# A change to a kernel

A Trainium2 kernel in raw Bass. Each change is traced through the code before it is run; then its result is given, and at the end why.

## The inputs

From the reference program:

~~~python
kernel_name = 'mk_gnn_ffn_d1_gnn_r64_a4e554'
~~~

The reference program's inputs, by name, type and shape:

~~~text
x: float32 [10000, 768]
src: int32 [5000]
dst: int32 [5000]
L0_gnn_W1: float32 [768, 768]
L0_gnn_a_src1: float32 [8, 96]
L0_gnn_a_dst1: float32 [8, 96]
L0_gnn_b1: float32 [768]
L0_gnn_W2: float32 [768, 768]
L0_gnn_a_src2: float32 [1, 768]
L0_gnn_a_dst2: float32 [1, 768]
L0_gnn_b2: float32 [768]
L0_ffn_gate_w: float32 [768, 8]
L0_ffn_w1: float32 [8, 768, 48]
L0_ffn_b1: float32 [8, 1, 48]
L0_ffn_w2: float32 [8, 48, 768]
L0_ffn_b2: float32 [8, 1, 768]
~~~

## The kernel

This version passes the check below. Parts that the changes do not touch are left out, as marked.

~~~python
from contextlib import ExitStack
import concourse.bass as bass
from concourse import mybir
ALU = mybir.AluOpType
ACT = mybir.ActivationFunctionType
AX = mybir.AxisListType
F32 = mybir.dt.float32
F32R = mybir.dt.float32r
BF16 = mybir.dt.bfloat16
I32 = mybir.dt.int32
P = 128
N, D = 10000, 768
E = 5000
KC = D // P
HEADS, HC = 8, 96
HR = P // HEADS
GE = 512
TG = GE // P
ET = -(-E // P)
EP = ET * P
EG = EP // GE
NG = -(-N // GE)
EXPERTS, HID = 8, 48
FH = EXPERTS * HID
FC = FH // P
HB = 80
HALF = D // 2
RW = D + 1
SLOPE = 0.2
# ... lines 30 to 32 left out
def wait(eng, sem, value):
    if isinstance(value, int) and value <= 0:
        return
    eng.wait_ge(sem, value)
# ... lines 37 to 42 left out
    def sb(self, name, shape, dt=F32):
        return self.ctx.enter_context(self.nc.sbuf_tensor(self.phase + name, shape, dt))
    def ps(self, name, shape=(P, 512), dt=F32):
        return self.ctx.enter_context(self.nc.psum_tensor(self.phase + name, list(shape), dt))
    def sem(self, name):
        self.made.append(self.ctx.enter_context(self.nc.semaphore(self.phase + name)))
        return self.made[-1]
# ... lines 50 to 63 left out
    s["ident"] = k.sb("ident", [P, P])
# ... lines 65 to 70 left out
    s["headmap"] = k.sb("headmap", [HEADS, P])
# ... lines 72 to 87 left out
        w2raw = k.sb("w2raw", [P, KC, D])
# ... lines 89 to 96 left out
        before = k.sb("before", [P, 2 * P])
        rows_before = k.sb("rows_before", [HB, HB])
        ones = k.sb("ones", [HB, P])
# ... lines 100 to 102 left out
        first = k.sb("first", [HB, P])
# ... lines 104 to 119 left out
        masks = k.sb("masks", [ET, 2, P])
# ... lines 121 to 127 left out
            k.sem("s_" + n) for n in ("key", "col", "w1", "av", "w2", "b", "iota", "prep", "dve", "oh", "sorted", "row",
                                      "rowst", "win", "maskst", "pn", "prod", "red", "split", "id", "vec", "hm", "edge",
                                      "onehot", "count", "node", "total", "off", "first", "run", "table", "got", "read",
                                      "last", "tri", "own")]
# ... lines 132 to 355 left out
def softmax_steps(dve, b, sem, g, np_, mask, mask_in, x_read):
    def first():
        dve.wait_ge(*mask_in)
        dve.wait_ge(sem["e_out"], g + 1)
        if sem["carry"](g):
            wait(dve, sem["z"], g)
            dve.tensor_copy(b["m"][:, 0:1], b["m"][:, GE:GE + 1])
        dve.scalar_tensor_tensor(b["e"][:], b["e"][:], SLOPE, b["e"][:], ALU.mult, ALU.max).then_inc(sem["lrelu"], 1)
        dve.wait_ge(sem["lrelu"], g + 1)
        dve.tensor_tensor_scan(b["m"][:, 1:GE + 1], mask[:, 0, :], b["e"][:], b["m"][:, 0:1],
                               ALU.min, ALU.max).then_inc(sem["m"], 1)
        dve.wait_ge(sem["m"], g + 1)
        wait(dve, *x_read)
        dve.tensor_tensor(b["x"][:, 1, :], b["e"][:], b["m"][:, 1:GE + 1], ALU.subtract)
        dve.tensor_tensor(b["x"][:, 0, :], b["m"][:, 0:GE], b["m"][:, 1:GE + 1], ALU.subtract).then_inc(sem["diff"], 1)
        dve.wait_ge(sem["diff"], g + 1)
        dve.scalar_tensor_tensor(b["x"][:, 0, :], b["x"][:, 0, :], 0.0, mask[:, 1, :], ALU.min,
                                 ALU.add).then_inc(sem["x"], 1)
    def second():
        dve.wait_ge(sem["exp"], g + 1)
        if sem["carry"](g):
            dve.tensor_copy(b["z"][:, 0:1], b["z"][:, GE:GE + 1]).then_inc(sem["zc"], 1)
            dve.wait_ge(sem["zc"], g)
        dve.tensor_tensor_scan(b["z"][:, 1:GE + 1], b["x"][:, 0, :], b["x"][:, 1, :], b["z"][:, 0:1],
                               ALU.mult, ALU.add).then_inc(sem["z"], 1)
        dve.wait_ge(sem["z"], g + 1)
        dve.tensor_tensor(b["x"][:, 0, :], b["x"][:, 0, :], b["z"][:, 0:GE], ALU.mult)
        dve.tensor_scalar(b["r"][:], b["z"][:, 1:GE + 1], 1e-16, None, ALU.add).then_inc(sem["zz"], 1)
        dve.wait_ge(sem["zz"], g + 1)
        dve.reciprocal(b["r"][:], b["r"][:]).then_inc(sem["rz"], 1)
        dve.wait_ge(sem["rz"], g + 1)
        dve.tensor_tensor(b["x"][:], b["x"][:], b["r"][:].unsqueeze(1).broadcast_to([np_, 2, GE]),
                          ALU.mult).then_inc(sem["ab"], 1)
    return first, second
def softmax_kit(k, np_):
    b = {"m": k.sb("run_max", [np_, GE + 1]), "z": k.sb("run_sum", [np_, GE + 1]), "e": k.sb("logit", [np_, GE]),
         "x": k.sb("expo", [np_, 2, GE]), "r": k.sb("rcp", [np_, GE])}
    sem = {n: k.sem("s_sm_" + n) for n in ("e_out", "lrelu", "m", "diff", "x", "exp", "zc", "z", "zz", "rz", "ab")}
    return b, sem
def gat_layer_1(nc, a, d, s):
    with ExitStack() as ctx:
        k = Kit(nc, ctx, "a_")
        xt = k.sb("xt", [P, 2, 2, KC, GE], F32R)
        xd = k.sb("xd", [P, 2, KC, 2 * P], F32R)
        raw = k.sb("raw", [P, 8, D])
        msg = k.sb("msg", [P, 2, GE])
        agg = k.sb("agg", [P, 2, GE])
# ... lines 403 to 405 left out
        rows = k.sb("rows", [P, 2, TG, P])
        ab = k.sb("ab", [P, 2, 2, GE])
        carry = k.sb("carry", [P, KC])
        mask = k.sb("mask", [HEADS, 2, 2, GE])
        b, sem = softmax_kit(k, HEADS)
# ... lines 411 to 422 left out
        T = [k.ps("p_t0"), k.ps("p_t1")]
        H = [k.ps("p_h0"), k.ps("p_h1")]
        LG, EX, AS, RO = k.ps("p_lg"), k.ps("p_ex"), k.ps("p_as"), k.ps("p_ro")
        raw_in, st, mask_in = k.sems("s_raw", 8), k.sems("s_st", 2), k.sems("s_mask", 2)
# ... lines 427 to 429 left out
            k.sem("s_" + n) for n in ("pos_ready", "passed_p", "passed_v", "pos_in", "staged", "stat", "mvr", "vv",
                                      "pw", "ln", "normed", "turned", "hi_out", "lo_out", "dlog", "lg_done",
                                      "ab_ex", "ab_out", "h_done", "msg_done", "agg_done", "car", "neg_done",
                                      "elu_done", "g_done", "tail_done", "rows_out", "as_done", "as_out", "st_as",
                                      "dflt", "init")]
        sem["carry"] = lambda g: not (isinstance(g, int) and g == 0)
# ... lines 436 to 445 left out
        def _(pool):
# ... lines 447 to 452 left out
            def gather(G, u):
                for j in (2 * u, 2 * u + 1):
                    q = 8 * G + j
                    wait(pool, turned, 2 * q - 14)
                    pool.tensor_copy(stage[:, j:j + 1], s["gidx"][:, bass.ds(q, 1)]).then_inc(staged, 1)
                    carried_wait(pool, passed_p, staged, q + 1)
                    pool.indirect_dma_start(raw[:, j, :], None, a["x"],
                                            bass.IndirectOffsetOnAxis(ap=stage[:, j:j + 1], axis=0)).then_inc(raw_in[j], 16)
                    pool.indirect_dma_start(pstage[:, j:j + 1], None, d["node_pos"],
                                            bass.IndirectOffsetOnAxis(ap=stage[:, j:j + 1], axis=0)).then_inc(pos_in, 16)
# ... lines 463 to 515 left out
                wait(sp, sem["ab"], g - 1)
# ... lines 517 to 554 left out
        def _(act):
            def normalise(G, u):
                r = 4 * G + u
                act.wait_ge(ln, r + 1)
                for n in range(2):
                    act.activation(raw[:, 2 * u + n, :], raw[:, 2 * u + n, :], ACT.Identity,
                                   bias=nmr[:, u % 2, n:n + 1], scale=rstd[:, u % 2, n:n + 1]).then_inc(normed, 1)
            def high(G, W, j):
                q = 8 * G + j
                if j in (0, 1):
                    wait(act, dlog, 2 * G)
                elif j in (2, 3):
                    act.wait_ge(dlog, 2 * G + 1)
                else:
                    wait(act, h_done, 6 * G - 6)
                for h in range(2):
                    act.wait_ge(turned, 2 * q + h + 1)
                    if j < 4:
                        out = xd[:, 0, 3 * h:3 * h + 3, (j % 2) * P:(j % 2 + 1) * P]
                    else:
                        out = xt[:, W, 0, 3 * h:3 * h + 3, (j - 4) * P:(j - 3) * P]
                    act.activation(out, T[h][:, 0:3 * P].rearrange("p (k j) -> p k j", k=3), ACT.Copy).then_inc(hi_out, 1)
            def logit_copy(G):
                act.wait_ge(lg_done, G + 1)
                wait(act, sem["ab"], G)
                act.activation(b["e"][:], LG[0:HEADS, :], ACT.Copy).then_inc(sem["e_out"], 1)
# ... lines 581 to 583 left out
            def ab_copy(g, w):
                wait(act, agg_done, 6 * g - 6)
                act.wait_ge(ab_ex, 2 * g + 1)
                act.activation(ab[:, w, 0, :], EX[:], ACT.Copy).then_inc(ab_out, 1)
                act.wait_ge(ab_ex, 2 * g + 2)
                act.activation(ab[:, w, 1, :], LG[:], ACT.Copy).then_inc(ab_out, 1)
# ... lines 590 to 654 left out
        def _(dve):
# ... lines 656 to 668 left out
            def low(G, W, j):
                q = 8 * G + j
                for h in range(2):
                    dve.wait_ge(hi_out, 2 * q + h + 1)
                    if j < 4:
                        v = xd[:, :, 3 * h:3 * h + 3, (j % 2) * P:(j % 2 + 1) * P]
                    else:
                        v = xt[:, W, :, 3 * h:3 * h + 3, (j - 4) * P:(j - 3) * P]
                    dve.tensor_tensor(v[:, 1], T[h][:, 0:3 * P].rearrange("p (k j) -> p k j", k=3), v[:, 0].bitcast(F32),
                                      ALU.subtract).then_inc(lo_out, 1)
            def scan_chunk(g, w, m):
                c = 6 * g + m
                if m == 0:
                    dve.wait_ge(ab_out, 2 * g + 2)
                dve.wait_ge(h_done, c + 1)
                dve.tensor_tensor(msg[:, m % 2, :], H[m % 2][:], ab[:, w, 1, :], ALU.mult).then_inc(msg_done, 1)
                wait(dve, elu_done, c - 1)
                wait(dve, pos_ready, c - 1)
                dve.wait_ge(msg_done, c + 1)
                dve.tensor_tensor_scan(agg[:, m % 2, :], ab[:, w, 0, :], msg[:, m % 2, :], carry[:, m:m + 1],
                                       ALU.mult, ALU.add).then_inc(agg_done, 1)
                dve.wait_ge(agg_done, c + 1)
                dve.tensor_copy(carry[:, m:m + 1], agg[:, m % 2, GE - 1:GE]).then_inc(car, 1)
                wait(dve, g_done, c - 1)
                dve.tensor_scalar(pos_part[:, m % 2, :], agg[:, m % 2, :], bm1[:, m:m + 1], -1.0, ALU.add,
                                  ALU.max).then_inc(pos_ready, 1)
            def softmax(G, W, loaded):
                return softmax_steps(dve, b, sem, G, HEADS, mask[:, W, :, :], (mask_in[W], loaded), (ab_ex, 2 * G))
            dve.wait_ge(init, 1)
            dve.tensor_scalar(bm1[:], s["b1col"][:], -1.0, None, ALU.add)
            dve.tensor_scalar(bdef[:, 1, :], s["b1col"][:], 0.0, None, ALU.min).then_inc(dflt, 1)
            dve.wait_ge(dflt, 2)
            dve.scalar_tensor_tensor(bdef[:, 0, :], bdef[:, 1, :], -1.0, bdef[:, 0, :], ALU.add, ALU.add).then_inc(dflt, 1)
            moments(0, 0)
            for u in range(4):
                if u < 3:
                    moments(0, u + 1)
                low(0, 0, 2 * u)
                low(0, 0, 2 * u + 1)
            first_, second_ = softmax(0, 0, 16)
            moments(1, 0)
            first_()
            moments(1, 1)
            second_()
            def body(g, w, nxt, chain):
                for m in range(6):
                    if nxt and 1 <= m <= 4:
                        low(g + 1, 1 - w, 2 * m - 1)
                    if nxt and m == 0:
                        low(g + 1, 1 - w, 0)
                    if nxt and m < 2:
                        moments(g + 1, m + 2)
                    if chain and m == 4:
                        moments(g + 2, 0)
                        moments(g + 2, 1)
                    if nxt and m == 4:
                        first_, second_ = softmax(g + 1, 1 - w, 8 * g + (24 if w else 16))
                        first_()
                    if nxt and 1 <= m < 4:
                        low(g + 1, 1 - w, 2 * m)
                    scan_chunk(g, w, m)
                    if nxt and m == 4:
                        second_()
            groups(dve, body)
        @block.tensor
        def _(pe):
            def turn(G, j):
                q = 8 * G + j
                pe.wait_ge(normed, q + 1)
                for h in range(2):
                    wait(pe, lo_out, 2 * q + h - 1)
                    for kk in range(3):
                        mm = pe.transpose(T[h][:, kk * P:(kk + 1) * P],
                                          raw[:, j, (3 * h + kk) * P:(3 * h + kk + 1) * P], s["ident"][:])
                    mm.then_inc(turned, 1)
            def passes(out, lhs, rhs, start, stop, lint=False):
                for i, (x, y) in enumerate(((0, 0), (1, 0), (0, 1))):
                    mm = pe.matmul(out, lhs(x), rhs(y), start=start and i == 0, stop=stop and i == 2, skip_group_check=lint)
                return mm
            def dst_logits(G, hh):
                pe.wait_ge(lo_out, 16 * G + 4 * hh + 4)
                if hh == 0:
                    wait(pe, ab_out, 2 * G)
                for kk in range(KC):
                    mm = passes(LG[0:HEADS, hh * 2 * P:(hh + 1) * 2 * P], lambda i: s["v1"][:, 1, i, kk, :],
                                lambda i: xd[:, i, kk, :], hh == 0 and kk == 0, False, True)
                mm.then_inc(dlog, 1)
            def src_logits(G, W):
                pe.wait_ge(lo_out, 16 * G + 16)
                for kk in range(KC):
                    mm = passes(LG[0:HEADS, :], lambda i: s["v1"][:, 0, i, kk, :], lambda i: xt[:, W, i, kk, :],
                                False, kk == KC - 1, True)
                mm.then_inc(lg_done, 1)
            def spread(g):
                pe.wait_ge(sem["ab"], g + 1)
                pe.matmul(EX[:], s["headmap"][:], b["x"][:, 0, :], start=True, stop=True).then_inc(ab_ex, 1)
                pe.matmul(LG[:], s["headmap"][:], b["x"][:, 1, :], start=True, stop=True).then_inc(ab_ex, 1)
            def products(g, w, m, part):
                c = 6 * g + m
                if part == 0:
                    wait(pe, msg_done, c - 1)
                for kk in (range(0, 3), range(3, KC))[part]:
                    mm = passes(H[m % 2][:], lambda i: s["w1s"][:, i, kk, m * P:(m + 1) * P],
                                lambda i: xt[:, w, i, kk, :], kk == 0, kk == KC - 1, True)
                if part == 1:
                    mm.then_inc(h_done, 1)
            def tail(g, m):
# ... lines 776 to 780 left out
                for t in range(TG):
                    mm = pe.matmul(AS[:, 2 * t:2 * t + 2], g1[:, m % 2, t * P:(t + 1) * P], s["v2"][:, m, :], start=(m == 0 and t == 0),
                                   stop=(m == 5), skip_group_check=True)
                if m == 5:
                    mm.then_inc(as_done, 1)
                for t in range(TG):
                    mm = pe.transpose(RO[:, t * P:(t + 1) * P], g1[:, m % 2, t * P:(t + 1) * P], s["ident"][:])
                mm.then_inc(tail_done, 1)
            pe.wait_ge(dflt, 3)
            for m in range(KC):
                mm = pe.matmul(AS[0:1, 0:2], bdef[:, 0, m:m + 1], s["v2"][:, m, :], start=(m == 0), stop=(m == KC - 1))
            mm.then_inc(dflt, 1)
            pe.wait_ge(dflt, 5)
            for j in range(8):
                turn(0, j)
                if j in (1, 3):
                    dst_logits(0, j // 2)
            src_logits(0, 0)
            def body(g, w, nxt, chain):
                for m in range(6):
                    products(g, w, m, 0)
                    if nxt and m in (1, 2):
                        dst_logits(g + 1, m - 1)
                    if nxt and m < 4:
                        turn(g + 1, 2 * m)
                    if nxt and m == 4:
                        src_logits(g + 1, 1 - w)
                    products(g, w, m, 1)
                    if m == 0:
                        spread(g)
                    if m >= 2:
                        tail(g, m - 2)
                    elif not (isinstance(g, int) and g == 0):
                        tail(g - 1, m + 4)
                    if nxt and m < 4:
                        turn(g + 1, 2 * m + 1)
            groups(pe, body)
            tail(EG - 1, 4)
            tail(EG - 1, 5)
def gat_layer_2(nc, a, d, s):
    with ExitStack() as ctx:
        k = Kit(nc, ctx, "b_")
# ... lines 823 to 836 stand in the diff
        w2s = k.sb("w2s", [P, 2, KC, D], F32R)
        weights = k.sb("weights", [P, KC, D])
        w1raw = weights[:, 0:FC, :].rearrange("p m n -> p (m n)").rearrange("p (k h u) -> p k h u", h=EXPERTS, u=HID)
        w2raw = weights[:, FC:2 * FC, :]
        T = [k.ps("p_t0"), k.ps("p_t1")]
# ... lines 842 to 851 stand in the diff
            with eng.Fori(0, (EG - 4) // 2) as i:
                body(2 * i + 1, 1, True, True)
                body(2 * i + 2, 0, True, True)
            body(EG - 3, (EG - 3) % 2, True, True)
            body(EG - 2, EG % 2, True, False)
# ... lines 857 to 865 stand in the diff
                carried_wait(pool, passed_p, staged, g + 1)
                for j in range(TG):
                    pool.indirect_dma_start(dlog[:, w, j:j + 1], None, d["dst_logit"],
# ... lines 869 to 915 stand in the diff
                             a["L0_gnn_W2"][h * HC:(h + 1) * HC, :].rearrange("(m r) n -> r m n", r=HR)).then_inc(w2_in, 16)
            mask_load(1, 1)
            sp.dma_start(bias[:], a["L0_gnn_b2"].partition_broadcast(P)).then_inc(bias_in, 16)
            sp.dma_start(d["layer2"][EP, :], a["L0_gnn_b2"]).then_inc(dflt, 16)
            sp.wait_ge(w2_lo, 1)
            for h in range(EXPERTS):
                sp.dma_start(w1raw[:, :, h, :], a["L0_ffn_w1"][h].rearrange("(k p) u -> p k u", p=P)).then_inc(ffn_in, 16)
                sp.dma_start(w2raw[h * HR:(h + 1) * HR, :, :],
                             a["L0_ffn_w2"][h].rearrange("(m r) n -> r m n", r=HR)).then_inc(ffn_in, 16)
            def body(g, w, nxt, chain):
# ... lines 926 to 932 stand in the diff
                sp.wait_ge(st[w], 16 * 2 * EG)
# ... lines 934 to 986 stand in the diff
                        act.activation(s["f1"][:, 0, kk, :].rearrange("p (m h r) -> p m h r", h=EXPERTS, r=HR),
                                       w1raw[:, kk, :, :].rearrange("p h (m r) -> p m h r", r=HR), ACT.Copy)
                    act.activation(s["f2"][:, 0, :, :], w2raw, ACT.Copy).then_inc(ffn_hi, 1)
            groups(act, body)
        @block.vector
        def _(dve):
# ... lines 993 to 1077 stand in the diff
                                       w2s[:, y, kk, h * HALF:(h + 1) * HALF], start=kk == 0 and i == 0,
# ... lines 1079 to 1102 stand in the diff
        k = Kit(nc, ctx, "f_")
        xt = k.sb("xt", [P, 2, 2, KC, GE], F32R)
        x1 = k.sb("x1", [P, 2, TG, D])
        raw = k.sb("raw", [P, TG, D])
        res = k.sb("res", [P, TG, D])
        hid = k.sb("hid", [P, FC, GE])
        hs = k.sb("hs", [P, 2, FC, GE], F32R)
        stage = k.sb("stage", [P, 2, TG], I32)
        stats = k.sb("stats", [P, 2, 2, 2, 6])
        mv = k.sb("mv", [P, 2, 2, 2])
        rstd = k.sb("rstd", [P, 2, 2])
        nmr = k.sb("nmr", [P, 2, 2])
        ln_const = k.sb("ln_const", [P, 6])
        b1 = k.sb("b1", [P, FC])
        graw = k.sb("graw", [P, KC, EXPERTS])
        gate = k.sb("gate", [P, KC, 2, EXPERTS], F32R)
        sel = k.sb("sel", [2 * EXPERTS, EXPERTS])
        b2raw = k.sb("b2raw", [96, D])
        b2s = k.sb("b2s", [96, D], F32R)
        spread_f = k.sb("spread_f", [96, P])
        spread_w = k.sb("spread_w", [96, P], F32R)
        cpad = k.sb("cpad", [P, TG, 96])
        ct = k.sb("ct", [96, GE], F32R)
        lg16 = k.sb("lg16", [2 * EXPERTS, GE])
        lg = k.sb("lg", [P, TG, EXPERTS])
        top = k.sb("top", [P, TG, 8])
        top_i = k.sb("top_i", [P, TG, 8], mybir.dt.uint32)
        top_f = k.sb("top_f", [P, TG, 2])
        iota_i = k.sb("iota_i", [P, EXPERTS], I32)
        iota_f = k.sb("iota_f", [P, EXPERTS])
        gap = k.sb("gap", [P, TG])
        wgt = k.sb("wgt", [P, 2, TG])
        onehot = k.sb("onehot", [P, 2, TG, EXPERTS])
        comb = k.sb("comb", [P, TG, EXPERTS])
        comb_hi = k.sb("comb_hi", [P, TG, EXPERTS], F32R)
        T = [k.ps("p_t0"), k.ps("p_t1")]
        H = [k.ps("p_h0"), k.ps("p_h1")]
        R = k.ps("p_r")
        ROW = [k.ps(f"p_row{i}") for i in range(3)]
        raw_in, st = k.sems("s_raw", TG), k.sems("s_st", TG)
        x_in = [k.sems(f"s_x{w}_", TG) for w in range(2)]
        (passed_p, passed_v, staged, init, added, stat, mvr, vv, pw, ln, normed, turned, hi_out, lo_out, router_done, lg16_out,
         sums_done, dv, gap_done, tanh_done, comb_done, ct_done, ct_out, ce_done, h_done, gelu_done, scaled, hhi, hlo,
         unit_done, row_out, small_in, consts) = [
            k.sem("s_" + n) for n in ("passed_p", "passed_v", "staged", "init", "added", "stat", "mvr", "vv", "pw", "ln", "normed", "turned",
                                      "hi", "lo", "router", "lg16", "sums", "dv", "gap", "tanh", "comb", "ct", "ct_out",
                                      "ce", "h", "gelu", "scaled", "hhi", "hlo", "unit", "row", "small", "consts")]
# ... lines 1150 to 1157 left out
        def rows_of(g, t):
            if isinstance(g, int) and g == NG - 1:
                return bass.ds(N - GE + t * P, P)
            return bass.ds(g * GE + t * P, P)
        @block.sync
        def _(sp):
# ... lines 1164 to 1174 left out
            for n in (0, 2):
                sp.dma_start(spread_f[32 * n:32 * n + EXPERTS, :], s["headmap"][:]).then_inc(small_in, 16)
            for t in range(TG):
                load(1, 1, t)
            def body(g, w, more):
                if isinstance(g, int) and g == NG - 1:
                    for t in range(TG):
                        sp.wait_ge(st[t], 16 * (NG - 1))
                for t in range(TG):
                    sp.wait_ge(row_out, 8 * g + 2 * t + 2)
                    if more:
                        load(g + 2, w, t)
                    sp.dma_start(out[rows_of(g, t), :], res[:, t, :]).then_inc(st[t], 16)
# ... lines 1188 to 1192 left out
            for t in range(TG):
                sp.wait_ge(st[t], 16 * NG)
        @block.gpsimd
        def _(pool):
# ... lines 1197 to 1204 left out
            pool.affine_select(out=sel[:], in_=sel[:], compare_op=ALU.not_equal, fill=1.0, base=0,
                               pattern=[[-1, EXPERTS]], channel_multiplier=1).then_inc(init, 1)
            pool.wait_ge(init, 1)
            pool.affine_select(out=sel[:], in_=sel[:], compare_op=ALU.not_equal, fill=1.0, base=-EXPERTS,
                               pattern=[[-1, EXPERTS]], channel_multiplier=1).then_inc(init, 1)
            def group(G, W):
                wait(pool, ln, 2 * G)
                pool.tensor_copy(stage[:, W, :], s["pnode"][:, bass.ds(TG * G, TG)]).then_inc(staged, 1)
                def gather(tiles):
                    for t in tiles:
                        wait(pool, turned, 8 * G - 8 + 2 * t + 2)
                        carried_wait(pool, passed_p, staged, G + 1)
                        pool.indirect_dma_start(raw[:, t, :], None, d["layer2"],
                                                bass.IndirectOffsetOnAxis(ap=stage[:, W, t:t + 1], axis=0)).then_inc(raw_in[t], 16)
                start = isinstance(G, int) and G == 0
                gather(range(TG))
                for u in range(2):
                    r = 2 * G + u
                    for t in (2 * u, 2 * u + 1):
# ... lines 1224 to 1227 left out
                        pool.tensor_tensor(x1[:, W, t, :], x1[:, W, t, :], raw[:, t, :], ALU.add).then_inc(added, 1)
                    pool.wait_ge(mvr, r + 1)
                    pool.tensor_tensor(rstd[:, u, :], mv[:, u, :, 1], ln_const[:, 2:4], ALU.add)
                    pool.tensor_tensor(nmr[:, u, :], mv[:, u, :, 0], ln_const[:, 4:6], ALU.mult).then_inc(vv, 1)
# ... lines 1232 to 1234 left out
                    pool.tensor_tensor(nmr[:, u, :], nmr[:, u, :], rstd[:, u, :], ALU.mult).then_inc(ln, 1)
# ... lines 1236 to 1241 left out
        def _(act):
            def normalise(G, W, t):
                act.wait_ge(ln, 2 * G + t // 2 + 1)
                act.activation(raw[:, t, :], x1[:, W, t, :], ACT.Identity, bias=nmr[:, t // 2, t % 2:t % 2 + 1],
                               scale=rstd[:, t // 2, t % 2:t % 2 + 1]).then_inc(normed, 1)
            def high(G, W, h):
                act.wait_ge(turned, 8 * G + h + 1)
                wait(act, h_done, 3 * G - 3)
                act.activation(xt[:, W, 0, 3 * (h % 2):3 * (h % 2) + 3, (h // 2) * P:(h // 2 + 1) * P],
                               T[h % 2][:, 0:3 * P].rearrange("p (k j) -> p k j", k=3), ACT.Copy).then_inc(hi_out, 1)
# ... lines 1252 to 1305 left out
        def _(dve):
            def moments(G, W, u):
                r = 2 * G + u
                wait(dve, normed, 4 * G - 4 + 2 * u + 2)
                for n in range(2):
# ... lines 1311 to 1316 left out
                    for h in range(2):
                        ins = dve.bn_stats(stats[:, u, n, h, :], x1[:, W, t, h * HALF:(h + 1) * HALF])
# ... lines 1319 to 1322 left out
            def low(G, W, h):
                dve.wait_ge(hi_out, 8 * G + h + 1)
                v = xt[:, W, :, 3 * (h % 2):3 * (h % 2) + 3, (h // 2) * P:(h // 2 + 1) * P]
                dve.tensor_tensor(v[:, 1], T[h % 2][:, 0:3 * P].rearrange("p (k j) -> p k j", k=3), v[:, 0].bitcast(F32),
                                  ALU.subtract).then_inc(lo_out, 1)
            DV = 8
            def best_two(g):
# ... lines 1330 to 1337 left out
                for t in range(TG):
                    ins = dve.max(top[:, t, :], lg[:, t, :])
                step(ins)
                dve.tensor_tensor(gap[:], top[:, :, 0], top[:, :, 1], ALU.subtract).then_inc(gap_done, 1)
                for t in range(TG):
                    ins = dve.max_index(top_i[:, t, :], top[:, t, :], lg[:, t, :])
                step(ins)
                step(dve.tensor_copy(top_f[:], top_i[:, :, 0:2]))
                for j in range(2):
                    ins = dve.tensor_tensor(onehot[:, j, :, :], iota_f[:].unsqueeze(1).broadcast_to([P, TG, EXPERTS]),
# ... lines 1348 to 1365 left out
            def scale(g, m):
# ... lines 1367 to 1372 left out
            def residual(g, w, u):
# ... lines 1374 to 1377 left out
                cols = slice(h * HALF, (h + 1) * HALF)
# ... lines 1379 to 1416 left out
        def _(pe):
            def turn(G, h):
                t = h // 2
                pe.wait_ge(normed, 4 * G + t + 1)
                wait(pe, lo_out, 8 * G + h - 1)
                for kk in range(3):
                    mm = pe.transpose(T[h % 2][:, kk * P:(kk + 1) * P],
                                      raw[:, t, (3 * (h % 2) + kk) * P:(3 * (h % 2) + kk + 1) * P], s["ident"][:])
                mm.then_inc(turned, 1)
            def router(G, W):
                pe.wait_ge(lo_out, 8 * G + 8)
                wait(pe, scaled, 3 * G)
                for kk in range(KC):
                    pe.matmul(R[0:2 * EXPERTS, :], gate[:, kk, :, :].rearrange("p n e -> p (n e)"), xt[:, W, 0, kk, :],
                              start=kk == 0, stop=False, skip_group_check=True)
                    mm = pe.matmul(R[0:EXPERTS, :], gate[:, kk, 0, :], xt[:, W, 1, kk, :], start=False,
                                   stop=kk == KC - 1, skip_group_check=True)
                mm.then_inc(router_done, 1)
            def sums(g):
                pe.wait_ge(lg16_out, g + 1)
                for t in range(TG):
                    mm = pe.matmul(R[:, t * EXPERTS:(t + 1) * EXPERTS], lg16[:, t * P:(t + 1) * P], sel[:],
                                   start=True, stop=True, skip_group_check=True)
                mm.then_inc(sums_done, 1)
            def weights_turn(g):
                pe.wait_ge(comb_done, 3 * g + 3)
                for t in range(TG):
                    mm = pe.transpose(R[0:96, t * P:(t + 1) * P], cpad[:, t, :], s["ident"][:])
# ... lines 1445 to 1448 left out
            def hidden(g, w, m, part):
                if part == 0:
                    wait(pe, gelu_done, 3 * g + m - 1)
                for kk in (range(0, 3), range(3, KC))[part]:
                    for i, (x, y) in enumerate(((0, 0), (1, 0), (0, 1))):
                        mm = pe.matmul(H[(w + m) % 2][:], s["f1"][:, x, kk, m * P:(m + 1) * P], xt[:, w, y, kk, :],
# ... lines 1455 to 1457 left out
            def unit(g, u, chunks):
                t, h = u // 2, u % 2
                cols = slice(h * HALF, (h + 1) * HALF)
# ... lines 1461 to 1464 left out
                for m in chunks:
                    if u == 0:
                        pe.wait_ge(hlo, 3 * g + m + 1)
                    for i, (x, y) in enumerate(((0, 0), (1, 0), (0, 1))):
                        mm = pe.matmul(ROW[u % 3][:, 0:HALF], hs[:, x, m, t * P:(t + 1) * P], s["f2"][:, y, m, cols],
# ... lines 1470 to 1501 left out
def build(nc, *arrays):
# ... lines 1503 to 1505 left out
    d = {
        "sorted_dst": nc.dram_tensor("sorted_dst", (EP + 2, 1), F32, kind="Internal").ap(),
        "masks": nc.dram_tensor("edge_masks", (2, EP), F32, kind="Internal").ap(),
        "node_pos": nc.dram_tensor("node_pos", (HB * P, 1), I32, kind="Internal").ap(),
        "layer1": nc.dram_tensor("layer1", (EP + 1, RW), F32, kind="Internal").ap(),
        "dst_logit": nc.dram_tensor("dst_logit", (EP + 1, 1), F32, kind="Internal").ap(),
        "layer2": nc.dram_tensor("layer2", (EP + 1, D), F32, kind="Internal").ap(),
# ... lines 1513 to 1540 left out
~~~

## The check

Each version is built for the chip and then run in the instruction-level simulator with its race detector on. The run must end, and the outputs must be finite and agree with the reference within bounds. A version can fail by a data race, a semaphore race, a deadlock, NaN or inf, wrong values, a read of memory that it has not written, or a refusal by the build. The simulator fills memory that was never written with NaN and refuses most reads of bytes that still belong to an earlier tile.

## Change 1, to the kernel above

~~~diff
--- before.py
+++ after.py
@@ -823,14 +823,17 @@
         xt = k.sb("xt", [P, 2, 2, KC, GE], F32R)
         raw = k.sb("raw", [P, 2, TG, RW])
         dlog = k.sb("dlog", [P, 2, TG])
-        lcol = k.sb("lcol", [P, 2, TG, HEADS])
-        msg = k.sb("msg", [P, 2, GE])
-        agg = k.sb("agg", [P, 2, GE])
-        ab = k.sb("ab", [P, 2, GE])
-        carry = k.sb("carry", [P, KC])
-        mask = k.sb("mask", [HEADS, 2, 2, GE])
-        b, sem = softmax_kit(k, HEADS)
-        sem["carry"] = lambda g: not (isinstance(g, int) and g == 0)
+        lcol = k.sb("lcol", [P, 2, TG])
+        agg = k.sb("agg", [P, KC, GE])
+        decay = k.sb("decay", [P, 2, GE])
+        mask = k.sb("mask", [1, 2, GE])
+        run_max = k.sb("run_max", [1, GE + 1])
+        run_sum = k.sb("run_sum", [1, GE + 1])
+        logit = k.sb("logit", [1, GE])
+        expo = k.sb("expo", [1, 2, GE])
+        ones = k.sb("ones", [1, P])
+        cols = k.sb("cols", [P, 2, 2, TG])
+        rz = k.sb("rz", [P, 2, TG])
         stage = k.sb("stage", [P, 2, 8], I32)
         bias = k.sb("bias", [P, D])
         rows = k.sb("rows", [P, 2, D])
@@ -842,10 +845,12 @@
         LG, EX = k.ps("p_lg"), k.ps("p_ex")
         ROW = [k.ps(f"p_row{i}") for i in range(4)]
         raw_in, st, mask_in = k.sems("s_raw", 2), k.sems("s_st", 2), k.sems("s_mask", 2)
-        (passed_p, staged, init, lcol_done, lg_done, ab_ex, ab_out, turned, msg_done, agg_done, car, hi_out, lo_out, lo_p,
-         unit_done, unit_out, row_out, bias_in, dflt, ffn_in, ffn_hi, ffn_lo, w2_in, w2_hi, w2_lo) = [
-            k.sem("s_" + n) for n in ("passed_p", "staged", "init", "lcol", "lg", "ab_ex", "ab_out", "turned", "msg", "agg",
-                                      "car", "hi", "lo", "lo_p", "unit", "unit_out", "row", "bias", "dflt", "ffn_in", "ffn_hi", "ffn_lo", "w2_in", "w2_hi", "w2_lo")]
+        (passed_p, staged, init, lcol_done, lg_done, lrelu, m_done, diff, shifted, exp_done, z_done, zc, back_done, cols_out,
+         rz_done, ex_done, decay_out, weighted, turned, agg_done, hi_out, lo_out, unit_done, row_out, bias_in, dflt, ffn_in,
+         ffn_hi, ffn_lo, w2_in, w2_hi, w2_lo) = [
+            k.sem("s_" + n) for n in ("passed_p", "staged", "init", "lcol", "lg", "lrelu", "m", "diff", "shifted", "exp", "z",
+                                      "zc", "back", "cols", "rz", "ex", "decay", "weighted", "turned", "agg", "hi", "lo", "unit",
+                                      "row", "bias", "dflt", "ffn_in", "ffn_hi", "ffn_lo", "w2_in", "w2_hi", "w2_lo")]
         block = k.block()
         def groups(eng, body):
             body(0, 0, True, True)
@@ -857,9 +862,10 @@
             body(EG - 1, (EG - 1) % 2, False, False)
         @block.gpsimd
         def _(pool):
-            pool.memset(b["m"][:, 0:1], 0.0)
-            pool.memset(b["z"][:, 0:1], 0.0)
-            pool.memset(carry[:], 0.0).then_inc(init, 1)
+            pool.memset(run_max[:, 0:1], 0.0)
+            pool.memset(run_sum[:, 0:1], 0.0)
+            pool.memset(ones[:], 1.0)
+            pool.memset(agg[:, :, GE - 1:GE], 0.0).then_inc(init, 1)
             def gather(g, w):
                 wait(pool, turned, 6 * g - 6)
                 pool.tensor_copy(stage[:, w, :], s["pos"][:, bass.ds(8 * g, 8)]).then_inc(staged, 1)
@@ -869,47 +875,30 @@
                                             bass.IndirectOffsetOnAxis(ap=stage[:, w, j:j + 1], axis=0)).then_inc(raw_in[w], 16)
                     pool.indirect_dma_start(raw[:, w, j, :], None, d["layer1"],
                                             bass.IndirectOffsetOnAxis(ap=stage[:, w, 4 + j:5 + j], axis=0)).then_inc(raw_in[w], 16)
-            def add_bias(g, tiles):
-                for t in tiles:
-                    pool.wait_ge(unit_out, 8 * g + 2 * t + 2)
-                    pool.tensor_tensor(rows[:, t % 2, :], rows[:, t % 2, :], bias[:], ALU.add).then_inc(row_out, 1)
             gather(0, 0)
             gather(1, 1)
             pool.wait_ge(w2_hi, 1)
             pool.tensor_tensor(w2s[:, 1, :, :], weights[:], w2s[:, 0, :, :].bitcast(F32), ALU.subtract).then_inc(w2_lo, 1)
-            def low(G, W, kk):
-                pool.wait_ge(hi_out, 6 * G + kk + 1)
-                pool.tensor_tensor(xt[:, W, 1, kk, :], agg[:, kk % 2, :], xt[:, W, 0, kk, :].bitcast(F32),
-                                   ALU.subtract).then_inc(lo_p, 1)
+            gather(2, 0)
             def body(g, w, nxt, chain):
-                if nxt:
-                    low(g + 1, 1 - w, 0)
-                    low(g + 1, 1 - w, 1)
-                add_bias(g, [0])
-                if nxt:
-                    low(g + 1, 1 - w, 2)
-                add_bias(g, [1])
                 if not isinstance(g, int) or g < EG - 3:
                     gather(g + 3, 1 - w)
-                add_bias(g, [2, 3])
-                if isinstance(g, int) and g == EG - 2:
+                if isinstance(g, int) and g == 0:
                     pool.wait_ge(ffn_hi, 1)
                     for kk in range(KC):
                         pool.tensor_tensor(s["f1"][:, 1, kk, :].rearrange("p (m h r) -> p m h r", h=EXPERTS, r=HR),
                                            w1raw[:, kk, :, :].rearrange("p h (m r) -> p m h r", r=HR),
                                            s["f1"][:, 0, kk, :].bitcast(F32).rearrange("p (m h r) -> p m h r", h=EXPERTS, r=HR),
                                            ALU.subtract)
-                    pool.tensor_tensor(s["f2"][:, 1, :, :], w2raw, s["f2"][:, 0, :, :].bitcast(F32), ALU.subtract).then_inc(ffn_lo, 1)
-            for kk in range(3):
-                low(0, 0, kk)
-            gather(2, 0)
-            pool.wait_ge(bias_in, 16)
+                    for m in range(FC):
+                        ins = pool.tensor_tensor(s["f2"][:, 1, m, :], w2raw[:, m, :], s["f2"][:, 0, m, :].bitcast(F32), ALU.subtract)
+                    ins.then_inc(ffn_lo, 1)
             groups(pool, body)
         @block.sync
         def _(sp):
             def mask_load(g, w):
-                wait(sp, sem["ab"], g - 1)
-                sp.dma_start(mask[:, w, :, :], d["masks"][:, bass.ds(g * GE, GE)].partition_broadcast(HEADS)).then_inc(mask_in[w], 16)
+                wait(sp, shifted, g - 1)
+                sp.dma_start(mask[:, w, :], d["masks"][0:1, bass.ds(g * GE, GE)]).then_inc(mask_in[w], 16)
             mask_load(0, 0)
             for h in range(HEADS):
                 sp.dma_start(weights[h * HR:(h + 1) * HR, :, :],
@@ -926,7 +915,7 @@
                 if chain:
                     mask_load(g + 2, w)
                 for t in range(TG):
-                    sp.wait_ge(row_out, 4 * g + t + 1)
+                    sp.wait_ge(row_out, 8 * g + 2 * t + 2)
                     sp.dma_start(d["layer2"][bass.ds(g * GE + t * P, P), :], rows[:, t % 2, :]).then_inc(st[t % 2], 16)
             groups(sp, body)
             for w in range(2):
@@ -934,53 +923,41 @@
             sp.wait_ge(dflt, 16)
         @block.scalar
         def _(act):
-            def logit_copy(G):
-                act.wait_ge(lg_done, G + 1)
-                wait(act, sem["ab"], G)
-                act.activation(b["e"][:], LG[0:HEADS, :], ACT.Copy).then_inc(sem["e_out"], 1)
             def exps(G):
-                act.wait_ge(sem["x"], G + 1)
-                act.activation(b["x"][:], b["x"][:], ACT.Exp).then_inc(sem["exp"], 1)
-            def ab_copy(G):
-                wait(act, agg_done, 6 * G)
-                act.wait_ge(ab_ex, 2 * G + 2)
-                act.activation(ab[:, 0, :], EX[:], ACT.Copy)
-                act.activation(ab[:, 1, :], LG[:], ACT.Copy).then_inc(ab_out, 1)
-            def unit_copy(g, u):
-                t, h = u // 2, u % 2
-                act.wait_ge(unit_done, 8 * g + u + 1)
-                if h == 0:
-                    wait(act, st[t % 2], 16 * (2 * g + t // 2))
-                act.activation(rows[:, t % 2, h * HALF:(h + 1) * HALF], ROW[u % 4][:, 0:HALF], ACT.Copy).then_inc(unit_out, 1)
+                act.wait_ge(shifted, G + 1)
+                act.activation(expo[:], expo[:], ACT.Exp).then_inc(exp_done, 1)
+            def decay_copy(G, W):
+                wait(act, agg_done, 6 * G - 6)
+                act.wait_ge(ex_done, G + 1)
+                act.activation(decay[:, W, :], EX[:], ACT.Copy).then_inc(decay_out, 1)
+            def weigh(G, W):
+                act.wait_ge(cols_out, G + 1)
+                for t in range(TG):
+                    act.activation(raw[:, W, t, 0:D], raw[:, W, t, 0:D], ACT.Copy, scale=cols[:, W, 0, t:t + 1]).then_inc(weighted, 1)
             def high(G, W, kk):
                 act.wait_ge(agg_done, 6 * G + kk + 1)
                 wait(act, unit_done, 8 * G - 8)
-                act.activation(xt[:, W, 0, kk, :], agg[:, kk % 2, :], ACT.Copy).then_inc(hi_out, 1)
+                act.activation(xt[:, W, 0, kk, :], agg[:, kk, :], ACT.Copy).then_inc(hi_out, 1)
             act.wait_ge(w2_in, 16 * HEADS)
             act.activation(w2s[:, 0, :, :], weights[:], ACT.Copy).then_inc(w2_hi, 1)
-            logit_copy(0)
             exps(0)
-            ab_copy(0)
+            weigh(0, 0)
+            decay_copy(0, 0)
             for kk in range(KC):
                 high(0, 0, kk)
                 if kk == 1:
-                    logit_copy(1)
-                if kk == 2:
                     exps(1)
-            ab_copy(1)
+            weigh(1, 1)
+            decay_copy(1, 1)
             def body(g, w, nxt, chain):
                 for u in range(8):
-                    if u >= 1:
-                        unit_copy(g, u - 1)
-                    if nxt and u < KC:
-                        high(g + 1, 1 - w, u)
-                    if chain and u == 2:
-                        logit_copy(g + 2)
-                    if chain and u == 3:
+                    if nxt and 1 <= u <= KC:
+                        high(g + 1, 1 - w, u - 1)
+                    if chain and u == 4:
                         exps(g + 2)
-                unit_copy(g, 7)
-                if chain:
-                    ab_copy(g + 2)
+                    if chain and u == 7:
+                        decay_copy(g + 2, w)
+                        weigh(g + 2, w)
                 if isinstance(g, int) and g == 0:
                     act.wait_ge(ffn_in, 16 * 2 * EXPERTS)
                     for kk in range(KC):
@@ -993,85 +970,127 @@
             def logit_columns(G, W):
                 dve.wait_ge(raw_in[W], 64 * (G - W) + 128)
                 wait(dve, lg_done, G - 1)
-                dve.tensor_tensor(lcol[:, W, :, :], raw[:, W, :, D:D + 1].broadcast_to([P, TG, HEADS]),
-                                  dlog[:, W, :].unsqueeze(2).broadcast_to([P, TG, HEADS]), ALU.add).then_inc(lcol_done, 1)
-            def scan_chunk(G, kk):
+                dve.tensor_tensor(lcol[:, W, :], raw[:, W, :, D], dlog[:, W, :], ALU.add).then_inc(lcol_done, 1)
+            def softmax_max(G, W):
+                dve.wait_ge(mask_in[W], 8 * (G - W) + 16)
+                dve.wait_ge(lg_done, G + 1)
+                if not (isinstance(G, int) and G == 0):
+                    dve.wait_ge(z_done, G)
+                    dve.tensor_copy(run_max[:, 0:1], run_max[:, GE:GE + 1])
+                dve.scalar_tensor_tensor(logit[:], LG[0:1, :], SLOPE, LG[0:1, :], ALU.mult, ALU.max).then_inc(lrelu, 1)
+                dve.wait_ge(lrelu, G + 1)
+                dve.tensor_tensor_scan(run_max[:, 1:GE + 1], mask[:, W, :], logit[:], run_max[:, 0:1],
+                                       ALU.min, ALU.max).then_inc(m_done, 1)
+                dve.wait_ge(m_done, G + 1)
+                wait(dve, back_done, G)
+                wait(dve, ex_done, G)
+                dve.tensor_tensor(expo[:, 1, :], logit[:], run_max[:, 1:GE + 1], ALU.subtract)
+                dve.tensor_tensor(expo[:, 0, :], run_max[:, 0:GE], run_max[:, 1:GE + 1], ALU.subtract).then_inc(diff, 1)
+                dve.wait_ge(diff, G + 1)
+                dve.tensor_tensor(expo[:, 0, :], expo[:, 0, :], mask[:, W, :], ALU.min).then_inc(shifted, 1)
+            def softmax_sum(G):
+                dve.wait_ge(exp_done, G + 1)
+                if not (isinstance(G, int) and G == 0):
+                    dve.tensor_copy(run_sum[:, 0:1], run_sum[:, GE:GE + 1]).then_inc(zc, 1)
+                    dve.wait_ge(zc, G)
+                dve.tensor_tensor_scan(run_sum[:, 1:GE + 1], expo[:, 0, :], expo[:, 1, :], run_sum[:, 0:1],
+                                       ALU.mult, ALU.add).then_inc(z_done, 1)
+            def columns(G, W):
+                dve.wait_ge(back_done, G + 1)
+                wait(dve, weighted, 4 * G - 4)
+                wait(dve, row_out, 8 * G - 8)
+                dve.tensor_copy(cols[:, W, :, :], LG[:, 0:2 * TG].rearrange("p (n t) -> p n t", n=2)).then_inc(cols_out, 1)
+                dve.wait_ge(cols_out, G + 1)
+                dve.tensor_scalar(rz[:, W, :], cols[:, W, 1, :], 1e-16, None, ALU.add).then_inc(rz_done, 1)
+                dve.wait_ge(rz_done, 2 * G + 1)
+                dve.reciprocal(rz[:, W, :], rz[:, W, :]).then_inc(rz_done, 1)
+            def scan_chunk(G, W, kk):
                 c = 6 * G + kk
                 if kk == 0:
-                    dve.wait_ge(ab_out, G + 1)
+                    dve.wait_ge(decay_out, G + 1)
                 dve.wait_ge(turned, c + 1)
-                dve.tensor_tensor(msg[:, kk % 2, :], T[kk % 2][:], ab[:, 1, :], ALU.mult).then_inc(msg_done, 1)
-                wait(dve, hi_out, c - 1)
-                if kk in (0, 1, 5):
-                    wait(dve, lo_out, 3 * G + (kk - 1 if kk < 3 else 1))
-                else:
-                    dve.wait_ge(lo_p, 3 * G + kk - 1)
-                dve.wait_ge(msg_done, c + 1)
-                dve.tensor_tensor_scan(agg[:, kk % 2, :], ab[:, 0, :], msg[:, kk % 2, :], carry[:, kk:kk + 1],
+                wait(dve, hi_out, c - 5)
+                wait(dve, lo_out, c - 5)
+                wait(dve, agg_done, c - 5)
+                dve.tensor_tensor_scan(agg[:, kk, :], decay[:, W, :], T[kk % 2][:], agg[:, kk, GE - 1:GE],
                                        ALU.mult, ALU.add).then_inc(agg_done, 1)
-                dve.wait_ge(agg_done, c + 1)
-                dve.tensor_copy(carry[:, kk:kk + 1], agg[:, kk % 2, GE - 1:GE]).then_inc(car, 1)
             def low(G, W, kk):
-                if kk < 3:
-                    return
                 dve.wait_ge(hi_out, 6 * G + kk + 1)
-                dve.tensor_tensor(xt[:, W, 1, kk, :], agg[:, kk % 2, :], xt[:, W, 0, kk, :].bitcast(F32),
+                dve.tensor_tensor(xt[:, W, 1, kk, :], agg[:, kk, :], xt[:, W, 0, kk, :].bitcast(F32),
                                   ALU.subtract).then_inc(lo_out, 1)
-            def softmax(G, W):
-                return softmax_steps(dve, b, sem, G, HEADS, mask[:, W, :, :], (mask_in[W], 8 * (G - W) + 16), (ab_ex, 2 * G))
+            def unit_rows(g, w, u):
+                t, h = u // 2, u % 2
+                dve.wait_ge(unit_done, 8 * g + u + 1)
+                if u == 0:
+                    dve.wait_ge(rz_done, 2 * g + 2)
+                if h == 0:
+                    wait(dve, st[t % 2], 16 * (2 * g + t // 2))
+                half = slice(h * HALF, (h + 1) * HALF)
+                dve.scalar_tensor_tensor(rows[:, t % 2, half], ROW[u % 4][:, 0:HALF], rz[:, w, t:t + 1], bias[:, half],
+                                         ALU.mult, ALU.add).then_inc(row_out, 1)
             dve.wait_ge(init, 1)
             logit_columns(0, 0)
-            first_, second_ = softmax(0, 0)
-            first_()
-            second_()
+            softmax_max(0, 0)
+            softmax_sum(0)
+            columns(0, 0)
             logit_columns(1, 1)
-            first_, second_ = softmax(1, 1)
             for kk in range(KC):
-                scan_chunk(0, kk)
-                low(0, 0, kk)
-                if kk == 1:
-                    first_()
-            second_()
+                scan_chunk(0, 0, kk)
+                if kk == 0:
+                    softmax_max(1, 1)
+                if kk >= 1:
+                    low(0, 0, kk - 1)
+            low(0, 0, KC - 1)
+            softmax_sum(1)
+            columns(1, 1)
+            dve.wait_ge(bias_in, 16)
             def body(g, w, nxt, chain):
+                if chain:
+                    logit_columns(g + 2, w)
                 for u in range(8):
+                    if nxt and 2 <= u <= KC + 1:
+                        low(g + 1, 1 - w, u - 2)
                     if nxt and 1 <= u <= KC:
-                        low(g + 1, 1 - w, u - 1)
-                    if nxt and u < KC:
-                        scan_chunk(g + 1, u)
+                        scan_chunk(g + 1, 1 - w, u - 1)
+                    unit_rows(g, w, u)
                     if chain:
-                        if u == 0:
-                            logit_columns(g + 2, w)
                         if u == 2:
-                            first_, second_ = softmax(g + 2, w)
-                            first_()
+                            softmax_max(g + 2, w)
                         if u == 4:
-                            second_()
+                            softmax_sum(g + 2)
+                        if u == 6:
+                            columns(g + 2, w)
             groups(dve, body)
         @block.tensor
         def _(pe):
             def logits(G, W):
                 pe.wait_ge(lcol_done, G + 1)
-                wait(pe, ab_out, G)
+                wait(pe, cols_out, G)
                 for t in range(TG):
-                    mm = pe.transpose(LG[0:HEADS, t * P:(t + 1) * P], lcol[:, W, t, :], s["ident"][:])
+                    mm = pe.transpose(LG[0:1, t * P:(t + 1) * P], lcol[:, W, t:t + 1], s["ident"][:])
                 mm.then_inc(lg_done, 1)
-            def spread(G):
-                pe.wait_ge(sem["ab"], G + 1)
-                pe.matmul(EX[:], s["headmap"][:], b["x"][:, 0, :], start=True, stop=True).then_inc(ab_ex, 1)
-                pe.matmul(LG[:], s["headmap"][:], b["x"][:, 1, :], start=True, stop=True).then_inc(ab_ex, 1)
+            def back(G):
+                pe.wait_ge(z_done, G + 1)
+                wait(pe, decay_out, G)
+                for t in range(TG):
+                    pe.transpose(LG[:, t:t + 1], expo[:, 1, t * P:(t + 1) * P], s["ident"][0:1, 0:1])
+                for t in range(TG):
+                    mm = pe.transpose(LG[:, TG + t:TG + t + 1], run_sum[:, 1 + t * P:1 + (t + 1) * P], s["ident"][0:1, 0:1])
+                mm.then_inc(back_done, 1)
+                pe.matmul(EX[:], ones[:], expo[:, 0, :], start=True, stop=True).then_inc(ex_done, 1)
             def turn(G, W, kk):
-                wait(pe, msg_done, 6 * G + kk - 1)
+                pe.wait_ge(weighted, 4 * G + 4)
+                wait(pe, agg_done, 6 * G + kk - 1)
                 for t in range(TG):
                     mm = pe.transpose(T[kk % 2][:, t * P:(t + 1) * P], raw[:, W, t, kk * P:(kk + 1) * P], s["ident"][:])
                 mm.then_inc(turned, 1)
             def unit(g, w, u):
                 t, h = u // 2, u % 2
                 if u == 0:
-                    pe.wait_ge(lo_out, 3 * g + 3)
-                    pe.wait_ge(lo_p, 3 * g + 3)
+                    pe.wait_ge(lo_out, 6 * g + 6)
                     if isinstance(g, int) and g == 0:
                         pe.wait_ge(w2_lo, 1)
-                wait(pe, unit_out, 8 * g + u - 3)
+                wait(pe, row_out, 8 * g + u - 3)
                 for kk in range(KC):
                     for i, (x, y) in enumerate(((0, 0), (1, 0), (0, 1))):
                         mm = pe.matmul(ROW[u % 4][:, 0:HALF], xt[:, w, x, kk, t * P:(t + 1) * P],
@@ -1079,24 +1098,21 @@
                                        stop=kk == KC - 1 and i == 2)
                 mm.then_inc(unit_done, 1)
             logits(0, 0)
-            spread(0)
+            back(0)
             for kk in range(KC):
                 turn(0, 0, kk)
                 if kk == 0:
                     logits(1, 1)
+            back(1)
             def body(g, w, nxt, chain):
-                if nxt:
-                    turn(g + 1, 1 - w, 0)
                 for u in range(8):
                     unit(g, w, u)
-                    if isinstance(g, int) and g == 0 and u == 0:
-                        spread(1)
-                    if nxt and u < KC - 1:
-                        turn(g + 1, 1 - w, u + 1)
+                    if nxt and u < KC:
+                        turn(g + 1, 1 - w, u)
                     if chain and u == 1:
                         logits(g + 2, w)
-                if chain:
-                    spread(g + 2)
+                    if chain and u == 5:
+                        back(g + 2)
             groups(pe, body)
 def moe_ffn(nc, a, d, s, out):
     with ExitStack() as ctx:
~~~

### Trace

1. The diff, hunk by hunk, all in `gat_layer_2`.
 - Tiles: `lcol` loses its head axis. `msg`, `ab`, `carry` and the softmax kit go. `agg` becomes [P, KC, GE]. `decay`, one-partition `run_max`, `run_sum`, `logit`, `expo`, `ones`, and `cols`, `rz` arrive.
 - Semaphores: a new list. `row_out` stays, `unit_out`, `lo_p`, `ab_out` go.
 - Pool: memsets change, `add_bias` and `low` go, `gather(2, 0)` moves up, the f1/f2 low part moves to group 0.
 - Sync: one mask row is loaded. The row store waits `row_out` at `8 * g + 2 * t + 2`.
 - Scalar: `decay_copy` and `weigh` replace the logit, `ab` and unit copies.
 - Vector: `softmax_max`, `softmax_sum`, `columns`, a new `scan_chunk`, `unit_rows`.
 - Tensor: `back` replaces `spread`. `LG` now carries logits on partition 0 and eight columns.

2. Trip counts. ET = 40, EP = 5120, EG = 10. `groups` runs g = 0, a loop over 1 to 6, then 7, 8, 9. `gather(g + 3, 1 - w)` runs for g = 0 to 6, reaching group 9. `gather(g+3)` waits `turned` at 6g+12, meaning all turns of group g+1, the last readers of `raw[:, 1-w]`. `raw_in[W]` at 64(G-W)+128 is 128 for G = 0, 256 for G = 2, matching 8 DMAs of 16 each. These close.

3. Masks. `mask_load(g, w)` waits `shifted` at g-1. The last reader of that slot is group g-2, whose `min` brings `shifted` to g-1. The wait on `mask_in[W]` at 8(G-W)+16 gives 16, then 32 for G = 2. Is dropping mask row 1 right? Row 0 already caps the running maximum before `ALU.max`, so it must be low at a segment start and high elsewhere. The minimum with the difference then leaves a low value at a start, and elsewhere the nonpositive difference. The exact stored values are in lines left out.

4. Algebra. `weigh` scales each edge row by its exponent, the scan applies `decay`, and `unit_rows` multiplies by 1/z after the linear W2 product and adds bias. Since W2 is linear and 1/z is one number per edge row, the order is interchangeable.

5. Operand legality: `dve.scalar_tensor_tensor(logit[:], LG[0:1, :], SLOPE, LG[0:1, :], ALU.mult, ALU.max)` has two tensor inputs in PSUM. The Trainium skill's page on PSUM says that a VectorE instruction may take at most one, and that a second is read as zeros with no error. On the chip, negative logits would become 0 in place of 0.2x. The page describes no refusal, so whether the build stops it cannot be settled here. The question stays open as a possible build refusal or a source of wrong values.

6. PSUM. Banks: T 2, LG, EX, ROW 4, total 8. `logits(G)` waits `cols_out` at G, so the column read of G-1 is finished. `back(G)` waits `z_done` at G+1, after the vector read of `LG` in `softmax_max(G)`. `EX` is protected by `wait(pe, decay_out, G)`. T: `turn` waits `agg_done` at c-1, the scan two chunks back. ROW: `row_out` at 8g+u-3 covers unit u-4. Closed.

7. `scan_chunk`: initial value `agg[:, kk, GE - 1:GE]` is zeroed by Pool before `init`, then written six chunks earlier, covered by `agg_done` c-5. Readers on Scalar and Vector are covered by `hi_out` and `lo_out` at c-5. `decay[:, W]` is rewritten after `agg_done` 6G-6, the scans of G-2. `expo` is rewritten after `back_done` and `ex_done` reach G, and `run_sum` is protected by that same `back_done` wait. Closed.

8. Prologue order. Vector: `softmax_max(0)`, `softmax_sum(0)`, `columns(0)`, scan 0, `softmax_max(1)`, remaining scans, `softmax_sum(1)`, `columns(1)`. Tensor: `logits(0)`, `back(0)`, turn 0, `logits(1)`, turns 1 to 5, `back(1)`. Scalar reaches `exps(1)` after `high(0,0,1)`, which needs `agg_done` 2, issued after `softmax_max(1)`. `columns(1)` has `weighted` at 0 and `row_out` at 0, both skipped. The prologue completes.

9. Body g = 0 on Vector, up to u = 6. `logit_columns(2, 0)` needs `raw_in[0]` 256; Pool issues `gather(2, 0)` after `turned` reaches 6. At u = 2 `softmax_max(2)` needs `lg_done` 3, from Tensor at u = 1. At u = 4 scan kk = 3 raises `agg_done` to 10, Scalar's `high(1,1,3)` and `exps(2)` run, and `softmax_sum(2)` follows. Tensor's `back(2)` comes after turn 5, which needs `agg_done` 10. `unit_rows` for u = 0 to 6 need `unit_done` up to 7; units wait `row_out` at u-3, at most 3. All this advances.

10. Is `wait(dve, row_out, 8 * G - 8)` in `columns` reachable at its call place? The call is `if u == 6: columns(g + 2, w)`, placed after `unit_rows(g, w, u)`. With g = 0, G = 2 and the wait is for 8. The only increment of `row_out` in the changed lines is `ALU.mult, ALU.add).then_inc(row_out, 1)` in `unit_rows`, one per unit. Pool's former increment was deleted with `add_bias`. After u = 0 to 6 the count is 7.

11. The eighth increment comes from `unit_rows(0, 0, 7)`, issued by Vector in the next trip of `for u in range(8)`, behind the wait. Vector's queue is in order, so it never gets past it. Could an earlier group supply it? Before body 0 no unit has run, so the count starts at 0. In general the wait is 8g+8 against 8g+7. The rewrite of `rz[:, w, :]` has to come after unit 7 of group g, which still reads `rz[:, w, 3:4]`; the wait is simply asked for one unit too early.

12. Consequences. Vector stops. `cols_out` stays at 2, so Scalar's `weigh(2, 0)` waits for 3 without end. Sync waits `row_out` 8 for t = 3. Tensor's `turn(2, ...)` waits `weighted` 12. No other engine adds to `row_out`, so nothing breaks the stop. The remaining Pool part, f1 and f2 low at g = 0, is ordered by `ffn_hi` and does not matter here.

13. Weighing. The stop at `columns(2, 0)` is certain on every schedule. The double PSUM input is a second fault: it would be met first only if the build rejects it, which the Trainium skill does not say. The forecast is a hang in group 0, with Vector waiting on its own later increment of `row_out`.

Verdict before the run: it deadlocks (chance of passing: 2 in 100).

### Result

The version was refused by the build.

~~~text
AssertionError: scalar_tensor_tensor: in0 and in1 cannot both be in PSUM; an instruction reads at most one non-scalar input from PSUM (copy one to SBUF first)
  line 1535, in build: gat_layer_2(nc, a, d, s)
  line 968, in gat_layer_2: @block.vector
  line 1033, in _: softmax_max(0, 0)
  line 980, in softmax_max: dve.scalar_tensor_tensor(logit[:], LG[0:1, :], SLOPE, LG[0:1, :], ALU.mult, ALU.max).then_inc(lrelu, 1)
~~~

## Trying a fix

Step 5 found it: `softmax_max` passes `LG[0:1, :]` as both `in0` and `in1`, refused at line 980 through `softmax_max(0, 0)`. One copy into `logit` supplies the SBUF operand. Steps 10 and 11 found the hang behind it; `columns` must follow unit 7.

~~~diff
--- before.py
+++ after.py
@@ -978,6 +978,8 @@
                     dve.wait_ge(z_done, G)
                     dve.tensor_copy(run_max[:, 0:1], run_max[:, GE:GE + 1])
-                dve.scalar_tensor_tensor(logit[:], LG[0:1, :], SLOPE, LG[0:1, :], ALU.mult, ALU.max).then_inc(lrelu, 1)
-                dve.wait_ge(lrelu, G + 1)
+                dve.tensor_copy(logit[:], LG[0:1, :]).then_inc(lrelu, 1)
+                dve.wait_ge(lrelu, 2 * G + 1)
+                dve.scalar_tensor_tensor(logit[:], logit[:], SLOPE, logit[:], ALU.mult, ALU.max).then_inc(lrelu, 1)
+                dve.wait_ge(lrelu, 2 * G + 2)
                 dve.tensor_tensor_scan(run_max[:, 1:GE + 1], mask[:, W, :], logit[:], run_max[:, 0:1],
                                        ALU.min, ALU.max).then_inc(m_done, 1)
@@ -1059,5 +1061,5 @@
                         if u == 4:
                             softmax_sum(g + 2)
-                        if u == 6:
+                        if u == 7:
                             columns(g + 2, w)
             groups(dve, body)
~~~

`logit` is filled from PSUM once and the leaky step then reads only SBUF; `lrelu` counts two per group and both waits follow that. With `columns` after `unit_rows(g, w, 7)`, `row_out` reaches 8g+8 and Scalar's `weigh` at u = 7 gets its `cols_out`. No tile or semaphore is added. The remaining risks are the scan whose initial value lies inside its own output, and the mask values in left-out lines. A pass is likely. Chance of passing: 80 in 100.

The patched version passed the check.

The pass confirms the two edits together; neither was run alone, so the hang at u = 6 was never observed, and the patched version was not run on a chip. The patch cures the refusal and keeps the change's design. It gives up little: one extra Vector copy and wait per group, and `columns(g + 2, w)` now stands after `unit_rows(g, w, 7)`, where its wait for `row_out` can be met.

## Why change 1 failed

The rule that decides is the message's own, and the Trainium skill's page on PSUM gives the same limit for VectorE. Before the change, Scalar's `logit_copy` moved the logits from `LG` into the SBUF tile `b["e"]`, and the leaky ReLU in `softmax_steps` read only that tile.

The second fault, found by recounting and not by a run, has its own rule: a wait in an in-order queue must not count an increment that only a later instruction of the same queue makes. Before the change, `row_out` was raised by Pool's `add_bias`, and no Vector instruction waited for it.

On a chip. The build refuses this version, so no program exists and nothing reaches a chip.

The trace in hindsight. Step 5 quoted the right line and the right limit, then left the build's answer open, and step 13 ranked the hang first. It assumed that a page describing zeros on the chip left a refusal undecided. A refusal precedes every run, and the operand pair was plain: `LG` comes from `k.ps`, and both inputs are the same slice of it. Step 5 also names only half of the wrong values: with the second input read as zeros, a positive logit would become 0.2x in place of x.

The hang of steps 10 and 11 recounts correctly: `columns(2, 0)` at u = 6 waits for `row_out` 8, while the units of u = 0 to 6 give 7. Step 12 places Tensor's stop too late: before any `turn(2, ...)`, `unit(1, 1, 0)` waits for `lo_out` 12, and Vector, stopped at u = 6, has raised it only to 11.

Step 7 did not discuss `run_max[:, 0:1]`. The copy into it has no increment of its own, but a wait on `lrelu`, which a later instruction of the same in-order Vector queue raises, stands between it and the scan. `softmax_steps` has the same order, and the patched version keeps it with two waits on `lrelu` there.

To carry over. When a change removes a copy out of PSUM and points a VectorE instruction at the bank directly, count its tensor inputs in PSUM: two, even the same slice twice, are refused by the build, which comes before any hang.
